# A change to a kernel

A Trainium2 kernel in raw Bass. Each change is traced through the code before it is run; then its result is given, and at the end why.

## The inputs

From the reference program:

~~~python
kernel_name = 'mk_flamingo_gated_d4_seqx_r8_97fbf6'
~~~

The reference program's inputs, by name, type and shape:

~~~text
x: float32 [2, 512, 128]
ctx_1024: float32 [2, 77, 128]
mask_1x1xSxS2_bk1: bool [1, 1, 512, 77]
mask_BxSx1_ik1: int32 [2, 512, 1]
g_xattn: float32 [4]
g_ffn: float32 [4]
L0_xattn_Wq: float32 [128, 128]
L0_xattn_Wk: float32 [128, 128]
L0_xattn_Wv: float32 [128, 128]
L0_xattn_Wp: float32 [128, 128]
L0_xattn_bp: float32 [128]
L0_xattn_lq1: float32 [4]
L0_xattn_lk1: float32 [4]
L0_xattn_lq2: float32 [4]
L0_xattn_lk2: float32 [4]
L0_xattn_subln_w: float32 [8]
L0_ffn_router_w: float32 [128, 8]
L0_ffn_w1: float32 [8, 128, 512]
L0_ffn_w2: float32 [8, 512, 128]
L1_xattn_Wq: float32 [128, 128]
L1_xattn_bq: float32 [128]
L1_xattn_Wk: float32 [128, 128]
L1_xattn_bk: float32 [128]
L1_xattn_Wv: float32 [128, 128]
L1_xattn_bv: float32 [128]
L1_xattn_Wo: float32 [128, 128]
L1_xattn_bo: float32 [128]
L1_ffn_W_r: float32 [128, 128]
L1_ffn_W_k: float32 [128, 128]
L1_ffn_W_v: float32 [128, 128]
L1_ffn_mu_r: float32 [128]
L1_ffn_mu_k: float32 [128]
L2_xattn_Wq: float32 [128, 128]
L2_xattn_bq: float32 [128]
L2_xattn_Wk: float32 [128, 128]
L2_xattn_bk: float32 [128]
L2_xattn_Wv: float32 [128, 128]
L2_xattn_bv: float32 [128]
L2_xattn_Wo: float32 [128, 128]
L2_xattn_bo: float32 [128]
L2_ffn_router_w: float32 [8, 128]
L2_ffn_router_bias: float32 [8]
L2_ffn_sw1: float32 [128, 256]
L2_ffn_sw3: float32 [128, 256]
L2_ffn_sw2: float32 [256, 128]
L2_ffn_ew1: float32 [8, 128, 128]
L2_ffn_ew2: float32 [8, 128, 128]
L3_xattn_Wq: float32 [128, 128]
L3_xattn_bq: float32 [128]
L3_xattn_Wk: float32 [128, 128]
L3_xattn_bk: float32 [128]
L3_xattn_Wv: float32 [128, 128]
L3_xattn_bv: float32 [128]
L3_xattn_Wo: float32 [128, 128]
L3_xattn_bo: float32 [128]
L3_ffn_mosa_router_w: float32 [128, 8]
L3_ffn_mosa_wqkv: float32 [128, 8, 192]
L3_ffn_mosa_wo: float32 [512, 128]
L3_ffn_dense_wqkv: float32 [128, 8, 192]
L3_ffn_dense_wo: float32 [512, 128]
~~~

## The kernel

This version passes the check below. Parts that the changes do not touch are left out, as marked.

~~~python
from contextlib import ExitStack
import numpy as np
import concourse.bass as bass
from concourse import mybir
F32 = mybir.dt.float32
I32 = mybir.dt.int32
U8 = mybir.dt.uint8
ALU = mybir.AluOpType
ACT = mybir.ActivationFunctionType
AX = mybir.AxisListType
D = 128
B = 2
T = 512
N = B * T
NT = N // 128
TB = T // 128
SK = 77
# ... lines 18 to 20 left out
EPS = 1e-5
# ... lines 22 to 24 left out
ATTN = [dict(layer=0, nsub=4, nh=8, qd=32, scale=0.5),
        dict(layer=2, nsub=2, nh=8, qd=64, scale=8 ** -0.5),
        dict(layer=3, nsub=2, nh=4, qd=64, scale=128 ** -0.5)]
for _c in ATTN:
    _c["rows"] = _c["nh"] * SK
    _c["chunks"] = [(c, min(128, _c["rows"] - c)) for c in range(0, _c["rows"], 128)]
KBANK = [4, 7, 6]
# ... lines 32 to 40 left out
SPARSE = [(0, "columns"), (0, "ranks")]
for _b in range(B):
    SPARSE += [(_b, s) for s in ("gather", "angles", "turn0", "swapped", "qk", "v", "turn1", "scores", "turn2",
                                 "weights", "turn3", "sums", "out0", "out1")]
SLOTS = SPARSE[:2] + [(0, None)] * 2 + SPARSE[2:16] + [(0, "y")] + SPARSE[16:]
def made(b, s):
    return SPARSE.index((b, s)) + 1
# ... lines 48 to 63 stand in the diff
    return before(a, side) + per * u + j // 2 + 1
POOL_SET = dict(ones=11, iota=12, mbias=13, mask3=14, slots=18, last=23)
def before(a, name):
    return sum(signals(c)[name] for c in ATTN[:a])
def columns(*widths):
    at, out = 0, {}
    for name, w in widths:
        out[name] = (at, at + w)
        at += w
    out["_"] = at
    return out
CONST = columns(("ident", 128), ("center", 128), ("tri", 128), ("ones", 128), ("mean", 1),
# ... lines 76 to 82 left out
ROWS = columns(("bk1", 128), ("bv1", 128))
def constants():
    c = np.zeros((128, CONST["_"]), np.float32)
# ... lines 86 to 89 left out
    put("ident", np.eye(128))
# ... lines 91 to 103 left out
    put("vmask8", r8[:, :, None] // SK == f // 8)
    put("vmask16", r16[:, :, None] // SK == f // 16)
    put("vone8", r8[:, :, None] // SK == np.arange(8))
    put("vone16", r16[:, :, None] // SK == np.arange(4))
# ... lines 108 to 110 left out
    d = np.zeros((128, CONST3["_"]), np.float32)
# ... lines 112 to 126 left out
def build(nc, A, out):
    with ExitStack() as ctx:
        sems = {}
        def S(name):
            if name not in sems:
                sems[name] = ctx.enter_context(nc.semaphore(name))
            return sems[name]
        def sb(name, shape, dt=F32):
            return ctx.enter_context(nc.sbuf_tensor(name, shape, dt))
        PS = ctx.enter_context(nc.psum_tensor("PS", [128, 8, 512], F32))
        cst = sb("cst", [128, CONST["_"]])
        cst3 = sb("cst3", [128, CONST3["_"]])
        cols = sb("cols", [128, COLS["_"]])
        rows = sb("rows", [1, ROWS["_"]])
        x = sb("x", [128, N])
        ctxr = sb("ctxr", [128, B, 8 * SK])
# ... lines 143 to 174 left out
        ident = C("ident")
# ... lines 176 to 179 left out
        mhalf = sb("mhalf", [128, 64])
# ... lines 181 to 195 left out
        mx = sb("mx", [128, 2, 8])
        PT = sb("PT", [128, 4, T])
# ... lines 198 to 203 left out
        rms = sb("rms", [128, B, 64])
        rmsr = sb("rmsr", [128, B, TB, 16])
# ... lines 206 to 210 left out
        WQ = [[wlate[:, t * 616:(t + 1) * 616] for t in range(3)] + [xc[:].rearrange("p b t -> p (b t)")[:, 0:616]],
              [wmoe[:, E * F + t * 616:E * F + (t + 1) * 616] for t in range(4)]]
        WQ = [WQ[0], WQ[1], WQ[1]]
        WK = [[PT[:, j, :] for j in range(4)] + [htokf[:, 0:T]], [PT[:, j, :] for j in range(4)] + [pool_iota[:, 0:T]]]
        WK = [WK[0], WK[1], WK[1]]
# ... lines 216 to 259 left out
        def _(sp):
            for n, group in enumerate(loads):
# ... lines 262 to 265 left out
                for name, dst in group:
                    shape, src = dst.shape, A[name]
                    if len(shape) == 3:
                        src = src.rearrange("p (a b) -> p a b", a=shape[1])
                    elif len(shape) == 4:
                        src = src.rearrange("p (a b c) -> p a b c", a=shape[1], b=shape[2])
                    sp.dma_start(dst, src).then_inc(S(f"loaded_{n}"), 16)
# ... lines 273 to 279 left out
        class Chain:
            def __init__(self, eng, name):
                self.eng, self.name, self.n = eng, name, 0
            def __call__(self, ins):
                self.n += 1
                ins.then_inc(S(self.name), 1)
# ... lines 286 to 288 left out
        def _(pe):
            def mm(o, l, r, start=True, stop=True):
                return nc.tensor.matmul(o, l, r, start=start, stop=stop, skip_group_check=True)
            def ln_centre(i, b):
                if i > 0:
                    pe.wait_ge(S("x_ready"), 2 * i + b - 1)
                elif b == 0:
# ... lines 296 to 302 left out
            def ln_spread(i, b):
                pe.wait_ge(S("ln_rstd"), 2 * i + b + 1)
                for t in range(TB):
                    last = nc.tensor.transpose(PS[:, 2 * b + 1, t * 128:(t + 1) * 128],
                                               rstd[:, b, t:t + 1].to_broadcast([128, 128]), ident)
# ... lines 308 to 312 left out
            def context(a, w, vbias):
                c = ATTN[a]
                nsub, qd, chunks = c["nsub"], c["qd"], c["chunks"]
                s_ = lambda n: S("at_" + n)
                arrived(pe, *(["ctx", "wa0"] if a == 0 else [f"wa{c['layer']}"]))
                for s in range(nsub):
                    last = mm(PS[0:qd, KBANK[a] + s // 2, (s % 2) * 154:(s % 2) * 154 + 154], w[:, 1, s * qd:(s + 1) * qd],
                              ctxr[:, :, 0:SK])
# ... lines 321 to 323 left out
                for b in range(B):
                    if b == 1 and a == 0:
                        pe.wait_ge(s_("v_placed"), 1)
                    for j, (c0, m) in enumerate(chunks):
                        o = PS[0:m, VBANK[a][b] + j // 4, (j % 4) * 128:(j % 4) * 128 + 128]
                        last = mm(o, ctxr[:, b, c0:c0 + m], w[:, 2, :])
                    last.then_inc(s_("values"), 1)
            def attention(a, i, w):
                c = ATTN[a]
                nsub, nh, qd = c["nsub"], c["nh"], c["qd"]
                chunks = c["chunks"]
# ... lines 335 to 338 left out
                pe.wait_ge(s_("k_placed"), before(a, "k_placed") + 1)
                for b in range(B):
# ... lines 341 to 343 left out
                    else:
                        if b == 1:
                            pe.wait_ge(s_("v_placed"), before(a, "v_placed") + 2)
                        for s in range(nsub):
                            mm(PS[0:qd, 4 + 2 * b + s, :], w[:, 0, s * qd:(s + 1) * qd], h[b]).then_inc(s_("query"), 1)
                units = [(b, s) for b in range(B) for s in range(nsub)]
                pe.wait_ge(S("pool_set"), POOL_SET["ones"])
                pe.wait_ge(s_("q_zeroed"), before(a, "q_zeroed") + 1)
                def scores(u, t):
                    b, s = units[u]
                    if s == 0 and t == 0:
                        pe.wait_ge(s_("k_built"), before(a, "k_built") + nsub * (b + 1))
# ... lines 356 to 363 stand in the diff
                    last.then_inc(s_("scores"), 1)
                def turn_keys(u, j):
                    g = u * len(chunks) + j
                    c0, m = chunks[j]
                    if j == 0:
# ... lines 369 to 379 stand in the diff
                    m = chunks[j][1]
                    pe.wait_ge(s_("odd" if j % 2 else "even"), copied(a, u, j))
                    if j == 0 and u > 0:
                        pe.wait_ge(s_("o_taken"), before(a, "o_taken") + u)
                    width = 64 + nh
                    for t in range(TB):
                        last = mm(PS[:, 6, t * width:(t + 1) * width], WK[a][j][0:m, t * 128:(t + 1) * 128],
                                  VA[a][0:m, b, s % 2, j, :], start=(j == 0 and t == 0), stop=(j == len(chunks) - 1))
                    if j == len(chunks) - 1:
                        last.then_inc(s_("weighed"), 1)
                def turn(b):
                    if a == 0:
                        pe.wait_ge(s_("rms_done"), b + 1)
                    pe.wait_ge(s_("o_taken"), before(a, "o_taken") + nsub * (b + 1))
                    if b == 1:
                        pe.wait_ge(s_("y_placed"), before(a, "y_placed") + 1)
                    for t in range(TB):
                        last = nc.tensor.transpose(PS[:, 7, t * 128:(t + 1) * 128], OT[:, b, 0, t * 128:(t + 1) * 128],
                                                   ident)
                    last.then_inc(s_("turned"), 1)
                def project(b):
                    pe.wait_ge(s_("att_done"), before(a, "att_done") + b + 1)
                    mm(PS[:, 7, :], w[:, 3, :], att[:, b, :]).then_inc(s_("projected"), 1)
                def ending(b):
                    if a == 0 and b == 0:
                        for _ in range(3):
                            yield lambda: None
                    yield lambda: turn(b)
                    yield lambda: project(b)
                todo = []
                def step():
                    if todo:
                        todo.pop(0)()
                for t in range(TB):
                    scores(0, t)
# ... lines 415 to 427 stand in the diff
                        step()
                ln_centre(i + 1, 0)
                if a > 0:
                    step()
                ln_variance(i + 1, 0)
                if a > 0:
                    step()
                ln_spread(i + 1, 0)
                while todo:
                    step()
                pe.wait_ge(s_("y_placed"), before(a, "y_placed") + B)
            def moe():
                arrived(pe, "rw0")
                for b in range(B):
# ... lines 442 to 447 left out
                    for t in range(TB):
                        n = b * TB + t
                        nc.tensor.transpose(PS[:, 4 + b, t * 128:(t + 1) * 128], h[b][:, t * 128:(t + 1) * 128], ident)
# ... lines 451 to 467 left out
                for t in range(NT):
                    last = nc.tensor.transpose(PS[:, 4 + t // 4, (t % 4) * 128:(t % 4) * 128 + 128],
                                               r8t[:, 5, t:t + 1].to_broadcast([128, 128]), ident)
                last.then_inc(S("moe_slots"), 1)
                for t in range(NT):
                    last = nc.tensor.transpose(PS[:, 6 + t // 4, (t % 4) * 128:(t % 4) * 128 + 128],
                                               r8t[:, 6, t:t + 1].to_broadcast([128, 128]), ident)
# ... lines 475 to 594 left out
            def final_layer():
# ... lines 596 to 610 left out
                def scores(u):
                    r, z = divmod(u, 2)
                    if u == 0:
                        pe.wait_ge(S("d_first"), 2)
                    else:
                        pe.wait_ge(S("d_roped"), 2 * (r + 1))
                        pe.wait_ge(S("d_max"), u)
                    for t in reversed(range(TB)):
                        if t == TB - 2:
                            pe.wait_ge(S("d_swap"), 4 * min(r + 2, NU // 2))
                            pe.wait_ge(S("d_raw"), 4 * min(r + 2, NU // 2))
                            if z == 1 and r >= 2:
                                pe.wait_ge(S("d_normed"), r - 1)
                        last = mm(PS[:, t, (3 - t) * 128:512], QK[r % 3][0:64, z, t * 128:(t + 1) * 128],
                                  QK[r % 3][0:64, 2 + z, 0:(t + 1) * 128])
                    last.then_inc(S("d_scores"), 1)
# ... lines 627 to 640 left out
                def weigh(u, k):
                    b, hd = divmod(u, NHD)
                    g = 4 * u + k
                    pe.wait_ge(S("d_masked"), g + 1)
                    if k == 0 and u > 0:
                        pe.wait_ge(S("d_taken"), u)
                        pe.wait_ge(S("d_den"), u)
                    at = hd // 2 * 192 + hd % 2 * 64
                    mm(PS[:, 6, k * 128:512], VD[b * TB + k][:, at:at + 128], PTB[:, g % 4, k * 128:512],
                       start=(k == 0), stop=(k == 3)).then_inc(S("d_weighed"), 1)
# ... lines 651 to 753 left out
                for u in range(NU):
# ... lines 755 to 757 left out
                    if u + 1 < NU:
                        scores(u + 1)
# ... lines 760 to 762 left out
                    weigh(u, 0)
# ... lines 764 to 766 left out
                    weigh(u, 1)
# ... lines 768 to 776 left out
                    weigh(u, 2)
                    weigh(u, 3)
# ... lines 779 to 794 left out
        def _(act):
            A_ = nc.scalar.activation
            def ln_squares(i, b):
                act.wait_ge(S("ln_centered"), 2 * i + b + 1)
                A_(sq[:, b, :], PS[:, centre_bank(i, b), :], ACT.Square).then_inc(S("ln_act"), 1)
                nc.scalar.copy(xc[:, b, :], PS[:, centre_bank(i, b), :]).then_inc(S("ln_act"), 1)
# ... lines 801 to 803 left out
            def context(a, kbias, kfunc, obias):
                c = ATTN[a]
                nsub, qd = c["nsub"], c["qd"]
                s_ = lambda n: S("at_" + n)
                act.wait_ge(s_("keys"), before(a, "keys") + 1)
                if a > 0:
                    act.wait_ge(s_("k_built"), before(a, "k_built"))
                    A_(small[:, 11 + a:12 + a], PS[:, KBANK[a], 400:401], ACT.Identity, bias=V(obias))
                for s in range(nsub):
                    src = PS[0:qd, KBANK[a] + s // 2, (s % 2) * 154:(s % 2) * 154 + 154]
                    dst = kT[0:qd, s, :]
                    if a > 0:
                        last = A_(dst, src, kfunc, bias=V(kbias, qd, s))
                    else:
                        last = nc.scalar.copy(dst, src)
                last.then_inc(s_("k_placed"), 1)
            def attention(a, i, qbias):
                c = ATTN[a]
                nsub, nh, qd = c["nsub"], c["nh"], c["qd"]
# ... lines 823 to 826 left out
                act.wait_ge(s_("q_zeroed"), before(a, "q_zeroed") + 1)
                for b in range(B):
                    for s in range(nsub):
                        if a == 0:
                            act.wait_ge(s_("query"), before(a, "query") + b + 1)
                            nc.scalar.copy(QA[0:qd, b, s, :],
                                           PS[s * qd:(s + 1) * qd, 4 + b, :]).then_inc(s_("q_placed"), 1)
                        else:
                            act.wait_ge(s_("query"), before(a, "query") + nsub * b + s + 1)
                            A_(QA[0:qd, b, s, :], PS[0:qd, 4 + 2 * b + s, :], ACT.Identity,
                               bias=V(qbias, qd, s)).then_inc(s_("q_placed"), 1)
                units = [(b, s) for b in range(B) for s in range(nsub)]
                chunks = c["chunks"]
                def root(b):
                    if b == 1:
                        act.wait_ge(s_("rms_eps"), 2)
                        A_(rmsr[:, b, :, :], rms[:, b, :].rearrange("p (t n) -> p t n", t=TB),
                           ACT.Sqrt).then_inc(s_("rms_r"), 1)
                def project(b):
                    act.wait_ge(s_("projected"), before(a, "projected") + b + 1)
                    A_(yb[:, b, :], PS[:, 7, :], ACT.Identity,
                       bias=V("bp") if a == 0 else small[:, 11 + a:12 + a]).then_inc(s_("y_placed"), 1)
                todo = []
                def step():
# ... lines 851 to 873 stand in the diff
                        else:
                            todo += [nothing]
                        todo += [lambda b=b: project(b)]
                    if b == 1 and u + 1 < len(units):
                        step()
                ln_squares(i + 1, 0)
                while todo:
                    step()
            def moe():
                ln_squares(1, 1)
                for b in range(B):
                    act.wait_ge(S("moe_logits"), b + 1)
                    nc.scalar.copy(htok[:, b * TB:(b + 1) * TB, :],
                                   PS[:, 4 + b, :].rearrange("p (t f) -> p t f", t=TB)).then_inc(S("moe_htok"), 1)
                act.wait_ge(S("moe_diff"), 1)
                A_(rt[:, 2, :], rt[:, 1, :], ACT.Exp).then_inc(S("moe_exp"), 1)
# ... lines 890 to 892 left out
                for k in range(2):
                    nc.scalar.copy(destb[:, k * 512:(k + 1) * 512], PS[:, 4 + k, :]).then_inc(S("moe_bcopied"), 1)
                act.wait_ge(S("moe_slots"), 2)
                for k in range(2):
                    nc.scalar.copy(gateb[:, k * 512:(k + 1) * 512], PS[:, 6 + k, :]).then_inc(S("moe_bcopied"), 1)
                for e in range(E):
# ... lines 899 to 901 left out
                    A_(hid[:, e % 2, :], PS[:, 4 + e % 2, :], ACT.Gelu_apprx_tanh).then_inc(S("moe_gelu"), 1)
            def linear():
                layernorm(2)
                for b in range(B):
                    act.wait_ge(S("lin_num"), b + 1)
                    nc.scalar.copy(yb[:, b, :], PS[:, 2 * b, :]).then_inc(S("lin_numc"), 1)
                for b in range(B):
                    act.wait_ge(S("lin_proj"), b + 1)
                    act.wait_ge(S("lin_att"), b + 1)
                    A_(yb[:, b, :], PS[:, 6 + b, :], ACT.Identity, bias=V("bo1")).then_inc(S("lin_y"), 1)
            def rwkv():
                layernorm(3)
                for b in range(B):
                    act.wait_ge(S("mix_up"), 2 * b + 1)
                    A_(yb[:, b, :], PS[:, 4 + 2 * b, :], ACT.Sigmoid).then_inc(S("mix_act"), 1)
                    act.wait_ge(S("mix_up"), 2 * b + 2)
                    A_(PTB[:, b, :], PS[:, 5 + 2 * b, :], ACT.Relu).then_inc(S("mix_act"), 1)
            def experts():
                ln_squares(5, 1)
                act.wait_ge(S("ex_logits"), 1)
                A_(rt[:, 0, :], PS[:, 6, 0:64], ACT.Sigmoid).then_inc(S("ex_sig"), 1)
                for n in range(20):
# ... lines 924 to 926 left out
                    A_(PTB[:, 4 + n % 4, :], PS[:, 2 + n % 2, :],
                       ACT.Silu if n < 4 else ACT.Gelu).then_inc(S("ex_act"), 1)
            def final_layer():
                def pair(r, j):
# ... lines 931 to 933 left out
                    for z in range(2):
                        nc.scalar.copy(QK[r % 3][0:64, 2 * j + z, :],
                                       PS[64 * z:64 * z + 64, j, :]).then_inc(S("d_raw"), 1)
                def router(b):
                    act.wait_ge(S("sp_router"), b + 1)
                    nc.scalar.copy(wk[32 * b:32 * b + 8, :], PS[0:8, 4 + b, :]).then_inc(S("sp_work"), 1)
                    act.wait_ge(S("sp_tokens"), b + 1)
                    nc.scalar.copy(htok[:, b * TB:(b + 1) * TB, :],
                                   PS[:, 6 + b, :].rearrange("p (t f) -> p t f", t=TB)).then_inc(S("sp_htok"), 1)
                def values(n):
                    act.wait_ge(S("d_values"), n + 1)
                    nc.scalar.copy(VD[n].rearrange("p (q c d) -> p q c d", q=4, c=3)[:, :, 0:3:2, :],
                                   PS[:, 6 + n % 2, :].rearrange("p (q c d) -> p q c d", q=4, c=2)
                                   ).then_inc(S("d_v_placed"), 1)
                def max_row(u):
                    r, z = divmod(u, 2)
                    act.wait_ge(S("d_max_row"), u + 1)
                    nc.scalar.copy(QK[r % 3][64:65, z, :], PS[0:1, 3, :]).then_inc(S("d_max_placed"), 1)
                def sparse(b, s):
                    if s in ("gather", "v", "weights", "sums") or s and s[:4] == "turn":
                        out, p = {"gather": (xg, 128), "v": (spv[:, 0, :], 64), "weights": (spv[:, 1, :], 64),
                                  "sums": (spo, 64)}.get(s) or (GT[int(s[4:])], 128)
                        act.wait_ge(S("sp_product"), made(b, s))
                        nc.scalar.copy(out, PS[0:p, 7, :]).then_inc(S("sp_taken"), 1)
                    elif s == "qk":
                        act.wait_ge(S("sp_product"), made(b, s))
                        nc.scalar.copy(sqk[:, 0, :], PS[0:64, 7, :])
                        nc.scalar.copy(sqk[:, 1, :], PS[64:128, 7, :]).then_inc(S("sp_taken"), 1)
                    elif s == "swapped":
                        act.wait_ge(S("sp_product"), made(b, s))
                        A_(sps[:, 0, :], PS[64:128, 7, 0:8], ACT.Exp, scale=-1.0).then_inc(S("sp_gate"), 1)
                    elif s == "scores":
                        act.wait_ge(S("sp_diff"), b + 1)
                        A_(spp, sdiff, ACT.Exp, scale=HP ** -0.5).then_inc(S("sp_p"), 1)
# ... lines 968 to 982 left out
                for u in range(NU):
# ... lines 984 to 1004 left out
                    nc.scalar.copy(dend[64 * z:64 * z + 64, r % 2, :],
# ... lines 1006 to 1008 left out
            A_(tg[:], V("g"), ACT.Tanh).then_inc(S("gates"), 1)
            act.wait_ge(S("lam_dots"), 2)
            A_(small[:, 2:4], small[:, 0:2], ACT.Exp).then_inc(S("gates"), 1)
# ... lines 1012 to 1020 left out
        def _(dve):
            link = Chain(dve, "dve_own")
            v = nc.vector
            def ln_eps(i, b):
                dve.wait_ge(S("ln_var"), 2 * i + b + 1)
                v.tensor_scalar(veps[:, b, :], PS[:, 2 * b + 1, 0:TB], EPS, None, ALU.add).then_inc(S("ln_veps"), 1)
# ... lines 1027 to 1035 left out
            def widen(dst, src, width):
                n = src.shape[2]
                return v.tensor_copy(dst.rearrange("p (t n w) -> p t n w", t=TB, n=n),
                                     src.unsqueeze(3).to_broadcast([128, TB, n, width]))
# ... lines 1040 to 1042 left out
            def context(a):
                c = ATTN[a]
                nh, chunks = c["nh"], c["chunks"]
                s_ = lambda n: S("at_" + n)
                vm = C("vmask8" if nh == 8 else "vmask16").rearrange("p (c f) -> p c f", f=64)
                full = [j for j, (_, m) in enumerate(chunks) if m == 128]
                for b in range(B):
                    dve.wait_ge(s_("values"), before(a, "values") + b + 1)
                    for z in range(2):
# ... lines 1052 to 1055 left out
                        m = chunks[-1][1]
# ... lines 1057 to 1060 left out
            def attention(a, i, layer):
                c = ATTN[a]
                nsub, nh, qd = c["nsub"], c["nh"], c["qd"]
                chunks = c["chunks"]
# ... lines 1065 to 1068 left out
                units = [(b, s) for b in range(B) for s in range(nsub)]
                def differences(u, t):
                    b, s = units[u]
                    n = TB * u + t
                    nb = c["rows"] // 308
                    view = lambda x: x.rearrange("p (j h k) -> p j h k", j=nb, k=SK)
                    tile = view(WQ[a][t][:, 0:c["rows"]])
                    src = PS[:, 2 * (n % 2):2 * (n % 2) + nb, 0:308].rearrange("p j (h k) -> p j h k", k=SK)
                    m = mx[:, n % 2, 0:nh]
                    dve.wait_ge(s_("scores"), before(a, "scores") + n + 1)
                    if a == 1:
                        for j in range(nb):
# ... lines 1081 to 1092 stand in the diff
                        v.tensor_tensor(tile, src, mb, ALU.subtract).then_inc(s_("diffs"), 1)
                def take(u):
                    b, s = units[u]
                    dve.wait_ge(s_("weighed"), before(a, "weighed") + u + 1)
                    z = s % 2
                    o = PS[:, 6, 0:TB * (64 + nh)].rearrange("p (t n) -> p t n", t=TB)
                    heads = lambda t: t.rearrange("p t (n f) -> p t n f", n=nh)
                    link(v.reciprocal(rec[:, b, :, 0:nh], o[:, :, 64:64 + nh]))
                    share = rec[:, b, :, 0:nh].unsqueeze(3).to_broadcast([128, TB, nh, 64 // nh])
                    dst = OT[:, b, 0, :].rearrange("p (t f) -> p t f", t=TB)[:, :, 64 * z:64 * z + 64]
                    if s < 2:
                        v.tensor_tensor(heads(dst), heads(o[:, :, 0:64]), share, ALU.mult).then_inc(s_("o_taken"), 1)
                    else:
                        second = OT[:, b, 1, 0:TB * 64].rearrange("p (t f) -> p t f", t=TB)
                        link(v.tensor_tensor(heads(second), heads(o[:, :, 0:64]), share, ALU.mult))
                        v.scalar_tensor_tensor(dst, second, small[:, 4:5], dst, ALU.mult, ALU.add).then_inc(s_("o_taken"), 1)
                def mean_squares(b):
                    dve.wait_ge(s_("o_taken"), nsub * (b + 1))
                    link(v.tensor_tensor(OT[:, b, 1, :], OT[:, b, 0, :], OT[:, b, 0, :], ALU.mult))
                    link(v.tensor_reduce(rms[:, b, :], OT[:, b, 1, :].rearrange("p (n f) -> p n f", f=8), AX.X, ALU.add))
                    ins = v.tensor_scalar(rms[:, b, :], rms[:, b, :], 1.0 / 8.0, EPS, ALU.mult, ALU.add)
                    if b == 1:
                        link(ins)
                        ins = v.reciprocal(rms[:, b, :], rms[:, b, :])
                    ins.then_inc(s_("rms_eps"), 1)
                def scale(b):
                    dve.wait_ge(s_("rms_r"), b + 1)
                    sums = OT[:, b, 0, :].rearrange("p (n f) -> p n f", f=8)
                    v.tensor_tensor(sums, sums, rmsr[:, b, :, :].rearrange("p t n -> p (t n)").unsqueeze(2)
                                    .to_broadcast([128, 64, 8]), ALU.mult).then_inc(s_("rms_done"), 1)
                def place(b):
                    dve.wait_ge(s_("turned"), before(a, "turned") + b + 1)
                    if a == 0:
                        ins = v.tensor_scalar(att[:, b, :], PS[:, 7, :], small[:, 5:6], None, ALU.mult)
                    else:
                        ins = v.tensor_copy(att[:, b, :], PS[:, 7, :])
                    ins.then_inc(s_("att_done"), 1)
                def add(b):
                    dve.wait_ge(s_("y_placed"), before(a, "y_placed") + b + 1)
                    if a == 2:
                        link(v.tensor_tensor(yb[:, b, :], yb[:, b, :], mask3f[:, b * T:(b + 1) * T], ALU.mult))
                    residual(b, layer)
                todo = []
                def step():
                    if todo:
                        todo.pop(0)()
                for t in range(TB):
                    differences(0, t)
                for u, (b, s) in enumerate(units):
                    for j in range(0, len(chunks), 2):
# ... lines 1143 to 1154 stand in the diff
                            mean_squares(b)
                            todo += [lambda: None] * 2 if b == 0 else []
                            todo += [lambda b=b: scale(b)]
                        todo += [lambda b=b: place(b), lambda b=b: add(b)]
                    if b == 1 and u + 1 < len(units):
                        step()
                if a > 0:
                    step()
                ln_eps(i + 1, 0)
                if a > 0:
                    step()
                ln_scale(i + 1, 0)
                while todo:
                    step()
            def first_max(vals, out_, tmp, m):
                v3 = lambda t: t.rearrange("p (t e) -> p t e", e=8)
                link(v.tensor_reduce(m, v3(vals), AX.X, ALU.max))
                link(v.tensor_tensor(v3(tmp), v3(vals), m.unsqueeze(2).to_broadcast([128, 8, 8]), ALU.is_equal))
                link(v.tensor_tensor(tmp, tmp, C("firstw"), ALU.mult))
                link(v.tensor_reduce(m, v3(tmp), AX.X, ALU.max))
                link(v.tensor_tensor(v3(out_), v3(tmp), m.unsqueeze(2).to_broadcast([128, 8, 8]), ALU.is_equal))
            v3 = lambda t: t.rearrange("p (t e) -> p t e", e=8)
            def moe():
# ... lines 1178 to 1181 left out
                link(v.tensor_reduce(r8t[:, 0, :], v3(rt[:, 0, :]), AX.X, ALU.max))
                v.tensor_tensor(v3(rt[:, 1, :]), v3(rt[:, 0, :]), r8t[:, 0, :].unsqueeze(2).to_broadcast([128, 8, 8]),
                                ALU.subtract).then_inc(S("moe_diff"), 1)
                first_max(rt[:, 0, :], rt[:, 3, :], rt[:, 5, :], r8t[:, 1, :])
                link(v.memset(rt[:, 4, 0:8], 0.0))
                for t in range(1, NT):
                    ins = v.tensor_tensor(rt[:, 4, t * 8:t * 8 + 8], rt[:, 4, t * 8 - 8:t * 8], rt[:, 3, t * 8 - 8:t * 8],
                                          ALU.add)
                    if t < NT - 1:
                        link(ins)
                ins.then_inc(S("moe_prefix"), 1)
                dve.wait_ge(S("moe_exp"), 1)
                link(v.tensor_reduce(r8t[:, 7, :], v3(rt[:, 2, :]), AX.X, ALU.add))
                link(v.reciprocal(r8t[:, 6, :], r8t[:, 7, :]))
                dve.wait_ge(S("moe_cum"), 1)
                link(v.tensor_tensor(rt[:, 6, :], PS[:, 7, 0:64], rt[:, 3, :], ALU.mult))
                link(v.tensor_reduce(r8t[:, 2, :], v3(rt[:, 6, :]), AX.X, ALU.add))
                link(v.tensor_tensor(rt[:, 7, :], C("slot0"), rt[:, 3, :], ALU.mult))
                link(v.tensor_reduce(r8t[:, 3, :], v3(rt[:, 7, :]), AX.X, ALU.add))
# ... lines 1201 to 1227 left out
            def linear():
                dve.wait_ge(S("lin_kv"), 1)
                link(v.tensor_scalar(kf[:], PS[0:SK, 4, 0:256].rearrange("p (b f) -> p b f", b=B), 8 ** -0.5, 0.0,
                                     ALU.mult, ALU.max))
                link(v.tensor_scalar(kf[:], kf[:], 1e-6, None, ALU.add))
                v.tensor_copy(vs[:], PS[0:SK, 4, 256:512].rearrange("p (b f) -> p b f", b=B)).then_inc(S("lin_kf"), 1)
                layernorm(2)
                dve.wait_ge(S("lin_sum"), 1)
                v.tensor_tensor(kvm[:], PS[:, 5, 0:256].rearrange("p (b f) -> p b f", b=B),
                                C("block8").unsqueeze(1).to_broadcast([128, B, 128]), ALU.mult)
                v.tensor_tensor(ksh[:], PS[:, 5, 256:288].rearrange("p (b f) -> p b f", b=B),
                                C("head8").unsqueeze(1).to_broadcast([128, B, 16]), ALU.mult).then_inc(S("lin_kvm"), 1)
# ... lines 1240 to 1243 left out
                for b in range(B):
# ... lines 1245 to 1247 left out
                    widen(xc[:, b, :], rmsr[:, b, :, :], 8).then_inc(S("lin_rec"), 1)
# ... lines 1249 to 1304 left out
            def final_layer():
# ... lines 1306 to 1313 left out
                def maxima(u):
# ... lines 1315 to 1317 left out
                    for t in range(TB):
                        ins = v.tensor_reduce(mxd[:, u % 2, t:t + 1], PS[:, t, (3 - t) * 128:512], AX.X, ALU.max)
                    ins.then_inc(S("d_max"), 1)
# ... lines 1321 to 1351 left out
                def sparse(b, s):
                    def product():
                        dve.wait_ge(S("sp_product"), made(b, s))
                    if s == "columns":
# ... lines 1356 to 1360 left out
                        for t in range(1, TB):
                            ins = v.tensor_tensor(selT[:, 1, t * 16:t * 16 + 16], selT[:, 1, t * 16 - 16:t * 16],
# ... lines 1363 to 1365 left out
                        ins.then_inc(S("sp_taken"), 1)
# ... lines 1367 to 1376 left out
                    elif s == "swapped":
                        product()
                        for j in range(2):
                            ins = v.tensor_tensor(trig[:, 2 + j, :], PS[32 * j:32 * j + 32, 7, :], trig[:, 1, :], ALU.mult)
                        ins.then_inc(S("sp_taken"), 1)
# ... lines 1382 to 1387 left out
                    elif s == "scores":
# ... lines 1389 to 1394 left out
                        v.tensor_tensor(h64(sdiff), h64(sdiff), sps[:, 1, :].unsqueeze(2).to_broadcast([64, 8, 64]),
                                        ALU.subtract).then_inc(S("sp_diff"), 1)
# ... lines 1397 to 1405 left out
                    elif s in ("out0", "out1"):
                        a = int(s[-1])
                        product()
                        for z in range(2):
                            ins = v.tensor_tensor(
# ... lines 1411 to 1414 left out
                        ins.then_inc(S("sp_taken"), 1)
# ... lines 1416 to 1425 left out
                v.tensor_tensor(first, first, C3("ropec", 0, 32).unsqueeze(1).to_broadcast([32, 2, T]),
# ... lines 1427 to 1434 left out
                for u in range(NU):
                    r, z = divmod(u, 2)
# ... lines 1437 to 1461 left out
            v.tensor_reduce(small[:, 0:1], small[:, 8:12], AX.X, ALU.add).then_inc(S("lam_dots"), 1)
            dve.wait_ge(S("lam_dots"), 1)
            link(v.tensor_tensor(small[:, 8:12], V("lq2"), V("lk2"), ALU.mult))
            v.tensor_reduce(small[:, 1:2], small[:, 8:12], AX.X, ALU.add).then_inc(S("lam_dots"), 1)
            dve.wait_ge(S("gates"), 2)
            link(v.tensor_tensor(small[:, 4:5], small[:, 3:4], small[:, 2:3], ALU.subtract))
# ... lines 1468 to 1483 left out
        def _(pool):
            g = nc.gpsimd
            def layernorm(i):
                for b in range(B):
                    pool.wait_ge(S("ln_veps"), 2 * i + b + 1)
                    g.tensor_tensor(rstd[:, b, :], veps[:, b, :], mhalf[:, 0:TB], ALU.pow).then_inc(S("ln_rstd"), 1)
            def zero_queries(a):
                c = ATTN[a]
                if a > 0:
                    pool.wait_ge(S("ln_rstd"), 8 if a == 1 else 12)
                g.memset(QA if a == 0 else QA[c["qd"]:128, :, 0:c["nsub"]], 0.0).then_inc(S("at_q_zeroed"), 1)
                pool.wait_ge(S("at_q_zeroed"), a + 1)
            def build(a, b):
                c = ATTN[a]
                qd = c["qd"]
                km = C({0: "kmask4", 1: "kmask8", 2: "kmask16"}[a], qd)
                if b == 0:
                    pool.wait_ge(S("at_k_placed"), before(a, "k_placed") + 1)
                for s in range(c["nsub"]):
# ... lines 1503 to 1508 stand in the diff
                    qk, swapped = QK[r % 3][0:32], den4[:]
                    if r == 0:
                        qk, swapped = qk[:, 1:4:2, :], den4[:, 1:4:2, :]
                    pool.wait_ge(S("d_raw"), 4 * (r + 1))
                    g.tensor_tensor(qk, qk, C3("ropec", 0, 32).unsqueeze(1).to_broadcast([32, qk.shape[1], T]),
                                    ALU.mult).then_inc(S("d_roped"), 1)
                    pool.wait_ge(S("d_roped"), 2 * r + 1)
# ... lines 1516 to 1528 left out
            g.memset(mhalf[:], -0.5).then_inc(S("pool_set"), 1)
            g.memset(hp[:, :, 0:1], 0.0).then_inc(S("pool_set"), 1)
            pool.wait_ge(S("pool_set"), 3)
            arrived(pool, "const")
            for a, one, nh in ((0, "vone8", 8), (2, "vone16", 4)):
                for b in range(B):
                    for z in range(2):
                        last = g.tensor_copy(VA[a][:, b, z, :, 64:64 + nh], C(one).rearrange("p (c n) -> p c n", n=nh))
                        last.then_inc(S("pool_set"), 1)
            zero_queries(0)
# ... lines 1539 to 1547 stand in the diff
            for a in (1, 2):
                for b in range(B):
                    build(a, b)
            arrived(pool, "maskq", "mask3")
            g.tensor_scalar(mbias[:], maskq[:], NEG, None, ALU.mult).then_inc(S("pool_set"), 1)
            g.tensor_copy(mask3f[:], mask3).then_inc(S("pool_set"), 1)
            layernorm(2)
            layernorm(3)
# ... lines 1556 to 1566 stand in the diff
                g.memset(QK[q][64:128, 0:2, :], 0.0).then_inc(S("pool_set"), 1)
                g.memset(QK[q][64:128, 2:4, :], -1.0).then_inc(S("pool_set"), 1)
# ... lines 1569 to 1574 stand in the diff
    A = {}
    A["xT"] = i["x"].reshape(N, D).T
    c = i["ctx_1024"].transpose(2, 0, 1)
    A["ctx"] = np.tile(c, (1, 1, 8)).reshape(D, -1)
    def pack(*ws):
        return np.concatenate([w for w in ws], 1)
    for l, o in ((0, "Wp"), (1, "Wo"), (2, "Wo"), (3, "Wo")):
        A[f"wa{l}"] = pack(*(i[f"L{l}_xattn_{n}"].T for n in ("Wq", "Wk", "Wv", o)))
# ... lines 1583 to 1603 left out
    cols = np.zeros((128, COLS["_"]), f)
# ... lines 1605 to 1620 left out
    A["rows"] = np.concatenate([i["L1_xattn_bk"], i["L1_xattn_bv"]])[None]
    m = i["mask_1x1xSxS2_bk1"].reshape(T, SK)
    A["maskq"] = m.reshape(TB, 128, SK).transpose(1, 0, 2).reshape(128, -1)
# ... lines 1624 to 1626 left out
def kernel(**inputs):
# ... lines 1628 to 1631 left out
    A = {k: nc.dram_tensor(k + "_dram", a.shape, mybir.dt.from_np(a.dtype), kind="ExternalInput").ap()
# ... lines 1633 to 1638 left out
~~~

## The check

Each version is built for the chip and then run in the instruction-level simulator with its race detector on. The run must end, and the outputs must be finite and agree with the reference within bounds. A version can fail by a data race, a semaphore race, a deadlock, NaN or inf, wrong values, a read of memory that it has not written, or a refusal by the build. The simulator fills memory that was never written with NaN and refuses most reads of bytes that still belong to an earlier tile. The race detector takes semaphore waits and drains, with what follows from them, as order. Queue order serves between TensorE's matmuls and transposes, except in the row-tile case below; on another engine it does not order a compute instruction's write after an earlier compute instruction's read, whatever the distance. It also counts as data races, when nothing orders them, two engines on one PSUM bank and 32-partition quadrant, reads included; two matmuls from different row tiles of one tiling mode into one bank and quadrant; and two Pool instructions in which different Q7 cores both read or both write the same 16 partitions, the cores being counted from each operand's start partition. A wait on an engine's compute instruction covers its earlier compute instructions. Most reads of SBUF or PSUM bytes last written under another tensor's name are refused, padding included.

## Change 1, to the kernel above

~~~diff
--- before.py
+++ after.py
@@ -48,16 +48,25 @@
 def slot(u, j):
     n = 3 * (u - FIRST_SPARSE) + j
     return SLOTS[n] if 0 <= n < len(SLOTS) else (0, None)
+def pool_tiles(c):
+    return [0, 1, 2, 3] if c["layer"] == 2 else [0, 2]
+TURNED_BANK = [0, 1, 4, 5, 2]
 def signals(c):
     units = B * c["nsub"]
     parts = units * len(c["chunks"])
     first = B if c["layer"] == 0 else 0
     return dict(q_zeroed=1, keys=1, k_placed=1, values=B, v_placed=B, query=B if c["layer"] == 0 else units, q_placed=units,
-                k_built=units, scores=units * TB, left=units * TB if c["layer"] == 2 else 0,
-                max_taken=units * TB if c["layer"] == 2 else 0, diffs=units * TB, exps=units * TB,
+                k_built=units, scores=units * TB, left=len(pool_tiles(c)) * units,
+                max_taken=len(pool_tiles(c)) * units, diffs=(TB - len(pool_tiles(c))) * units,
+                pool_diffs=len(pool_tiles(c)) * units, exps=units * TB,
                 turned_keys=parts, even=units * ((len(c["chunks"]) + 1) // 2), odd=units * (len(c["chunks"]) // 2),
                 weighed=units, o_taken=units,
                 rms_eps=first, rms_r=first, rms_done=first, turned=B, att_done=B, projected=B, y_placed=B)
+def tile_done(a, name, u, t):
+    tiles = pool_tiles(ATTN[a])
+    if name == "diffs":
+        tiles = [k for k in range(TB) if k not in tiles]
+    return before(a, name) + len(tiles) * u + tiles.index(t) + 1
 def copied(a, u, j):
     c, side = ATTN[a], "odd" if j % 2 else "even"
     per = (len(c["chunks"]) + 1 - j % 2) // 2
@@ -356,8 +365,14 @@
                         pe.wait_ge(s_("q_placed"), before(a, "q_placed") + nsub * (b + 1))
                     n = TB * u + t
                     if n >= 2:
-                        name = "left" if a == 1 else "diffs"
-                        pe.wait_ge(s_(name), before(a, name) + n - 1)
+                        v_, t_ = divmod(n - 2, TB)
+                        for name in ("left", "max_taken") if t_ in pool_tiles(c) else ("diffs",):
+                            pe.wait_ge(s_(name), tile_done(a, name, v_, t_))
+                    if u > 0 and t == 0:
+                        pe.wait_ge(s_("even"), copied(a, u - 1, 0))
+                        pe.wait_ge(s_("odd"), copied(a, u - 1, 1))
+                    if u > 0 and t == 1 and len(chunks) == 5:
+                        pe.wait_ge(s_("even"), copied(a, u - 1, 4))
                     for j in range(c["rows"] // 308):
                         last = mm(PS[:, 2 * (n % 2) + j, 0:308], QA[:, b, s, t * 128:(t + 1) * 128],
                                   KA[a][:, b, s, j * 308:(j + 1) * 308])
@@ -369,11 +384,8 @@
                         pe.wait_ge(s_("exps"), before(a, "exps") + TB * (u + 1))
                     if g == 0:
                         pe.wait_ge(s_("q_placed"), before(a, "q_placed") + nsub * B)
-                    if j >= 2:
-                        name = "odd" if j % 2 else "even"
-                        pe.wait_ge(s_(name), copied(a, u, j - 2))
                     for t in range(TB):
-                        last = nc.tensor.transpose(PS[0:m, 4 + g % 2, t * 128:(t + 1) * 128], WQ[a][t][:, c0:c0 + m], ident)
+                        last = nc.tensor.transpose(PS[0:m, TURNED_BANK[j], t * 128:(t + 1) * 128], WQ[a][t][:, c0:c0 + m], ident)
                     last.then_inc(s_("turned_keys"), 1)
                 def weigh(u, j):
                     b, s = units[u]
@@ -415,13 +427,17 @@
                 for u in range(len(units)):
                     for j in range(len(chunks)):
                         turn_keys(u, j)
-                    for k in range(max(TB, len(chunks))):
-                        if k < TB and u + 1 < len(units):
-                            scores(u + 1, k)
-                        if k < len(chunks):
-                            weigh(u, k)
-                        if k == 1:
-                            step()
+                    if u + 1 < len(units):
+                        scores(u + 1, 0)
+                        scores(u + 1, 1)
+                    weigh(u, 0)
+                    if u + 1 < len(units):
+                        scores(u + 1, 2)
+                        scores(u + 1, 3)
+                    weigh(u, 1)
+                    step()
+                    for j in range(2, len(chunks)):
+                        weigh(u, j)
                     if units[u][1] == nsub - 1:
                         todo += ending(units[u][0])
                     if units[u][0] == 1 and u + 1 < len(units):
@@ -851,23 +867,34 @@
                     if todo:
                         todo.pop(0)()
                 nothing = lambda: None
+                def out(u, t):
+                    if a != 1:
+                        n = TB * u + t
+                        nb = c["rows"] // 308
+                        act.wait_ge(s_("scores"), before(a, "scores") + n + 1)
+                        nc.scalar.copy(WQ[a][t][:, 0:c["rows"]].rearrange("p (j n) -> p j n", j=nb),
+                                       PS[:, 2 * (n % 2):2 * (n % 2) + nb, 0:308]).then_inc(s_("left"), 1)
                 def weights(u, t):
-                    act.wait_ge(s_("diffs"), before(a, "diffs") + TB * u + t + 1)
+                    name = "pool_diffs" if t in pool_tiles(c) else "diffs"
+                    act.wait_ge(s_(name), tile_done(a, name, u, t))
                     tile = WQ[a][t][:, 0:c["rows"]]
                     A_(tile, tile, ACT.Exp, scale=c["scale"]).then_inc(s_("exps"), 1)
-                for t in range(TB):
-                    weights(0, t)
+                def unit_weights(u):
+                    out(u, 0)
+                    weights(u, 0)
+                    out(u, 2)
+                    for t in range(1, TB):
+                        weights(u, t)
+                unit_weights(0)
                 for u, (b, s) in enumerate(units):
                     for j in range(1, len(chunks), 2):
                         m = chunks[j][1]
                         g = u * len(chunks) + j
                         act.wait_ge(s_("turned_keys"), before(a, "turned_keys") + g + 1)
-                        nc.scalar.copy(WK[a][j][0:m, :], PS[0:m, 4 + g % 2, :]).then_inc(s_("odd"), 1)
-                    for t in range(TB):
-                        if u + 1 < len(units):
-                            weights(u + 1, t)
-                        if t == 1:
-                            step()
+                        nc.scalar.copy(WK[a][j][0:m, :], PS[0:m, TURNED_BANK[j], :]).then_inc(s_("odd"), 1)
+                    if u + 1 < len(units):
+                        unit_weights(u + 1)
+                    step()
                     if s == nsub - 1:
                         if a == 0:
                             todo += [nothing] * 4 if b == 0 else [lambda: root(1)]
@@ -1081,12 +1108,17 @@
                             ins = v.tensor_tensor(tile[:, j], src[:, j], mbias[:, t, :].unsqueeze(1).to_broadcast([128, 4, SK]),
                                                   ALU.add)
                         ins.then_inc(s_("left"), 1)
-                        dve.wait_ge(s_("left"), before(a, "left") + n + 1)
+                        dve.wait_ge(s_("left"), tile_done(a, "left", u, t))
                         src = tile
                         if n >= 2:
-                            dve.wait_ge(s_("diffs"), before(a, "diffs") + n - 1)
+                            dve.wait_ge(s_("pool_diffs"), before(a, "pool_diffs") + n - 1)
                         link(v.tensor_reduce(m.rearrange("p (j h) -> p j h", j=nb), src, AX.X, ALU.max))
                         v.tensor_scalar(m, m, 0.5 * NEG, None, ALU.max).then_inc(s_("max_taken"), 1)
+                    elif t in pool_tiles(c):
+                        if u or t:
+                            w_, t_ = divmod(n - 2, TB)
+                            dve.wait_ge(s_("pool_diffs"), tile_done(a, "pool_diffs", w_, t_))
+                        v.tensor_reduce(m.rearrange("p (j h) -> p j h", j=nb), src, AX.X, ALU.max).then_inc(s_("max_taken"), 1)
                     else:
                         link(v.tensor_reduce(m.rearrange("p (j h) -> p j h", j=nb), src, AX.X, ALU.max))
                         mb = m.rearrange("p (j h) -> p j h", j=nb).unsqueeze(3).to_broadcast([128, nb, 4, SK])
@@ -1143,12 +1175,11 @@
                         m = chunks[j][1]
                         g = u * len(chunks) + j
                         dve.wait_ge(s_("turned_keys"), before(a, "turned_keys") + g + 1)
-                        v.tensor_copy(WK[a][j][0:m, :], PS[0:m, 4 + g % 2, :]).then_inc(s_("even"), 1)
+                        v.tensor_copy(WK[a][j][0:m, :], PS[0:m, TURNED_BANK[j], :]).then_inc(s_("even"), 1)
                     for t in range(TB):
                         if u + 1 < len(units):
                             differences(u + 1, t)
-                        if t == 1:
-                            step()
+                    step()
                     take(u)
                     if s == nsub - 1:
                         if a == 0:
@@ -1503,6 +1534,15 @@
                     g.tensor_tensor(KA[a][0:qd, b, s, :].rearrange("p (n k) -> p n k", k=SK),
                                     kT[0:qd, s, b * SK:(b + 1) * SK].unsqueeze(1).to_broadcast([qd, c["nh"], SK]),
                                     km.unsqueeze(2).to_broadcast([qd, c["nh"], SK]), ALU.mult).then_inc(S("at_k_built"), 1)
+            def differences(a, u0=0, u1=None):
+                c = ATTN[a]
+                for u in range(u0, u1 or B * c["nsub"]):
+                    for t in pool_tiles(c):
+                        tile = WQ[a][t][:, 0:c["rows"]].rearrange("p (n k) -> p n k", k=SK)
+                        pool.wait_ge(S("at_left"), tile_done(a, "left", u, t))
+                        pool.wait_ge(S("at_max_taken"), tile_done(a, "max_taken", u, t))
+                        g.tensor_tensor(tile, tile, mx[:, t % 2, 0:c["nh"]].unsqueeze(2).to_broadcast([128, c["nh"], SK]),
+                                        ALU.subtract).then_inc(S("at_pool_diffs"), 1)
             def final_layer():
                 layernorm(7)
                 def rope(r):
@@ -1539,9 +1579,11 @@
             build(0, 0)
             layernorm(0)
             build(0, 1)
+            differences(0, 0, 5)
             pool.wait_ge(S("at_rms_eps"), 1)
             g.tensor_tensor(rmsr[:, 0, :, :], rms[:, 0, :].rearrange("p (t n) -> p t n", t=TB),
                             mhalf[:].rearrange("p (t n) -> p t n", t=TB), ALU.pow).then_inc(S("at_rms_r"), 1)
+            differences(0, 5)
             g.iota(pool_iota[:], [[1, 1024]], base=0, channel_multiplier=0,
                    allow_small_or_imprecise_dtypes=True).then_inc(S("pool_set"), 1)
             layernorm(1)
@@ -1556,11 +1598,7 @@
             pool.wait_ge(S("x_ready"), 2 * 4)
             zero_queries(1)
             layernorm(4)
-            for n in range(B * ATTN[1]["nsub"] * TB):
-                tile = WQ[1][n % TB].rearrange("p (n k) -> p n k", k=SK)
-                pool.wait_ge(S("at_max_taken"), n + 1)
-                g.tensor_tensor(tile, tile, mx[:, n % 2, :].unsqueeze(2).to_broadcast([128, 8, SK]),
-                                ALU.subtract).then_inc(S("at_diffs"), 1)
+            differences(1)
             layernorm(5)
             pool.wait_ge(S("ln_rstd"), 2 * 6)
             for q in range(2):
@@ -1569,6 +1607,7 @@
             pool.wait_ge(S("x_ready"), 2 * 6)
             zero_queries(2)
             layernorm(6)
+            differences(2)
             final_layer()
 def layout(i):
     f = np.float32
~~~

### Trace

1. The hunks, in order.
 - Helpers: `pool_tiles` gives [0,1,2,3] for layer 2 and [0,2] for the other two. `TURNED_BANK = [0, 1, 4, 5, 2]`. `signals` gives `left`, `max_taken`, `pool_diffs` and `diffs` new counts, and `tile_done` indexes them.
 - PE `scores`: new waits on `left`, `max_taken` or `diffs` of tile n-2, and on `even`/`odd` copies of the previous unit.
 - PE `turn_keys`: banks from `TURNED_BANK`; the j >= 2 copy wait goes.
 - PE unit loop: a new order of scores and weigh.
 - ACT: new `out` copies scores from PSUM to `WQ` and signals `left`; `weights` waits on `pool_diffs` or `diffs`; steps move.
 - DVE: for a=1 the semaphore names change; a new branch for pool tiles reduces the maximum and signals `max_taken`; copies use new banks; the step moves.
 - Pool: `differences(a, u0, u1)` replaces the loop for a=1 and also runs for a=0 and a=2.

2. Counts. For a=0 there are 8 units, so `left` = `max_taken` = `pool_diffs` = 16 and `diffs` = 2*8 = 16. For a=1 with 4 units: 16, 16, 16 and 0. For a=2: 8, 8, 8, 8. `tile_done(0, "left", 0, 0)` = 1, (0,2) gives 2, and (7,2) gives 0+14+1+1 = 16, the total. `tile_done(0, "diffs", 0, 3)` = 2. For a=1, `left` of (u,t) is 16+4u+t+1. These agree with the increments.

3. Does `at_left`, raised by ACT for a=0 and by DVE for a=1, let a wait be met by the wrong engine? A wait for 17 in a=1 needs all 16 ACT increments first, and those feed Pool, the exps and then the PE's `turn_keys` before a=1 starts. The two sets are ordered, so no semaphore race shows here.

4. The turned banks. `turn_keys(u, 0)` waits on `exps` of TB*(u+1), so every score tile of unit u has been read before banks 0, 1 and 2 are overwritten. Banks 4 and 5 in unit u were last copied out as chunks 2 and 3 of unit u-1. `weigh(u-1, 2)` and `weigh(u-1, 3)` wait on those copies earlier in PE order, which covers the removed j >= 2 wait. Bank 2 is covered by `weigh(u-1, 4)`. `scores(u, 0)` into banks 0 and 1 waits on `copied(a, u-1, 0)` and `copied(a, u-1, 1)`. `scores(u, 1)` waits on chunk 4, for a=0 that is 3(u-1)+3. For a=2 only three chunks exist, so bank 2 is not a turned bank. These reuses are ordered.

5. `WK` reuse: the DVE copy of (u+1, 0) waits on `turned_keys`, issued after every `weigh(u, j)` on PE. The Trainium skill's TensorE page says matmuls complete in program order, so those reads are over.

6. `WQ` tiles: `out(u+1, 0)` on ACT writes `WQ[a][0]` after waiting for `scores(u+1, 0)`, which PE issues after the transposes of unit u. Those in turn waited on `exps`, so the earlier Exp writes are ordered too. Pool then waits `at_left` before its subtract, and `weights` waits `pool_diffs`. Pool touches only SBUF (`WQ`, `mx`), which is legal.

7. `mx` slot 0 serves t=0 and t=2. DVE waits on `pool_diffs` of n-2 before writing: at (0,2) it waits for (0,0), value 1; at (1,0) for (0,2), value 2; at (7,2) for (7,0), value 15. Slot 1 is DVE only. The write at t=3 follows the read of t=1 through PE, since `scores(u, 3)` waits `diffs` of (u,1). Both slots are ordered.

8. Can the Pool order hang? `differences(0, 0, 5)` covers units 0 to 4. DVE takes unit 3 and raises `rms_eps` after `differences(4, t)`, all of which Pool has served. Then the pow runs, then units 5 to 7. DVE needs `pool_diffs` of (5,0) only after it has raised `rms_eps`. At u=5 DVE runs `scale(0)` before `take(5)`, PE reaches `turn(0)` after weighing unit 5, and DVE `place(0)` comes after `take(5)`. At u=6 PE projects, ACT evacuates after `unit_weights(7)`, and DVE adds. No cycle is found. For a=2 Pool runs `differences(2)` after `layernorm(6)` and before layernorm 7, as the data flow requires.

9. Now the two readers of one score tile. ACT, in `out(0, 0)`, does `act.wait_ge(s_("scores"), before(a, "scores") + n + 1)`, that is 1. It then copies from `PS[:, 2 * (n % 2):2 * (n % 2) + nb, 0:308]`, which is banks 0 and 1 over 128 partitions.
 DVE, in `differences(0, 0)`, waits `dve.wait_ge(s_("scores"), before(a, "scores") + n + 1)`, also 1. With a=0 and t=0 it enters `elif t in pool_tiles(c)`. There `src` is still the PSUM view set above, `PS[:, 2 * (n % 2):2 * (n % 2) + nb, 0:308]`; only the a == 1 branch does `src = tile`. So `v.tensor_reduce(m..., src, AX.X, ALU.max)` reads banks 0 and 1 as well.

10. Does any wait order these two reads? `if u or t` is false at u=0, t=0, so DVE waits for nothing more. Nothing in `out` waits on `max_taken`, and the DVE branch does not wait on `left`. Pool and PE wait on both, but only after both reads.
 At (0,2) DVE waits `pool_diffs` 1 and ACT has waited the same in `weights(0, 0)`. Both then wait on `scores` 3 and read banks 0 and 1 again, still with no order between them. The middle trip (3,0) and the last (7,2) are alike: the extra wait concerns tile n-2, not the other reader of tile n. For a=2 the same happens in bank 0.

11. Do two reads matter? The Trainium skill's PSUM page says that two engines on one bank and quadrant at once collide, ScalarE read against VectorE read included, even on the same bytes. The check also counts reads. So `out` and the reduction are an unordered bank conflict in all four quadrants. For a=1, only DVE reads the scores from PSUM, so that case stays clean.

12. Weighing: bank reuse, counts, `mx` handoff and the Pool order all close. The conflict of ACT `out` and DVE `tensor_reduce` on banks 0 and 1 stands from the first score tile of a=0, on every schedule, since neither engine waits for the other. It comes before any later possible trouble. The forecast is a data race in the form of a PSUM bank conflict.

Verdict before the run: it fails with a data race (chance of passing: 4 in 100).

### Result

The version failed with a data race.

~~~text
PsumBankConflict: PSUM bank conflict (core 0): Activation READ(PS) and the earlier DVE READ(PS) both use PSUM bank 0, partitions 0-31, and nothing orders them: the earlier instruction is DVE instruction #22 and engine Activation is only synchronized with DVE instructions through #21.
Prior Instruction I-3526 : DVE TensorReduce wait:S[at_scores]>=1 out=[dt.float32@mx_set:[[16, 128], [1, 8]]] in=[dt.float32@PS_set:[[4096, 128], [512, 2], [77, 4], [1, 77]]] op=AluOpType.max axis=AxisListType.X  update:S[at_max_taken]++1
Current Instruction I-2668 : ACT TensorCopy wait:S[at_scores]>=1 out=[dt.float32@wlate_set:[[2048, 128], [1, 616]]] in=[dt.float32@PS_set:[[4096, 128], [512, 2], [1, 308]]]  update:S[at_left]++1
~~~

## Trying a fix

Steps 9 to 11 found this. The current instruction I-2668 is ACT `out(0, 0)` raising `at_left`; the prior I-3526 is the DVE maximum, instruction #22. Both wait only on `at_scores` 1. DVE needs ACT's `left` of the same tile in the pool branch, which also serves a=2.

~~~diff
--- before.py
+++ after.py
@@ -1116,4 +1116,5 @@
                         v.tensor_scalar(m, m, 0.5 * NEG, None, ALU.max).then_inc(s_("max_taken"), 1)
                     elif t in pool_tiles(c):
+                        dve.wait_ge(s_("left"), tile_done(a, "left", u, t))
                         if u or t:
                             w_, t_ = divmod(n - 2, TB)
~~~

The copy by ACT now precedes the DVE maximum for every shared tile of a=0 and a=2, and PE already waits for both before reusing the banks. The new risk is a cycle: `out(u, 2)` follows `weights(u, 0)`, which needs Pool and `max_taken` of (u,0), but DVE has raised that before it waits for (u,2). So none closes. What remains is a second fault in left-out lines, such as a load that reuses `wlate`. Chance of passing: 83 in 100.

The patched version passed the check.

The run confirms that one wait on `left` cures the conflict for a=0 and a=2, with the maximum still read from PSUM; the patched version was not run on a chip. It gives up the overlap of ACT's copy with DVE's maximum of the same tile. The waits on `left` in PE and Pool for these tiles now follow from `max_taken`. The fear about loads into `wlate` was a guess at left-out lines.

## Why change 1 failed

The rule is that two engines which read one PSUM bank and quadrant need an order, as two writers do. The check states it, and the Trainium skill's PSUM page measured a ScalarE read against a VectorE read raising the error on 20 of 20 executes, mostly with wrong data. Before the change DVE was the only printed reader of these score tiles. Both engines are released by the same semaphore value, so harm on a chip is likely; not run.

The trace in hindsight. Steps 9 to 11 decided it. One statement is too wide: step 7, "Slot 1 is DVE only". For a=1, `pool_tiles` is [0, 1, 2, 3] and Pool reads `mx[:, t % 2, 0:c["nh"]]`, so it reads slot 1 at t=1 and t=3; there DVE's wait on `at_pool_diffs` for n >= 2 orders the reuse. Step 10 also has DVE's two waits at (0,2) in the wrong order: the code waits on `scores` 3 first and on `pool_diffs` 1 after it. Neither wait orders DVE's read against ACT's copy of that tile, so the finding holds. The counts of step 2 recompute. The patched version keeps the turned banks, the PE waits on `even` and `odd`, the `mx` waits and the Pool order with the pow between two calls of `differences`, so its pass bears out the findings of steps 4 and 8, and of step 7 for both slots, in the simulator.

To carry over. When a change adds a second engine that copies a PSUM tile out, check whether another engine may read that bank and quadrant with no order between the two reads. Either a wait orders them, or one reader takes the SBUF copy instead, after a wait for the copy.
